# A change to a kernel

A Trainium2 kernel in raw Bass. Each change is traced through the code before it is run; then its result is given, and at the end why.

## The inputs

From the reference program:

~~~python
kernel_name = 'mk_sandwich_d2_jaxref_r8_0c69f5'
~~~

The reference program's inputs, by name, type and shape:

~~~text
L0_attn_u: float32 [2, 2048, 128]
L0_attn_in_proj_w: float32 [642, 128]
L0_attn_conv_w: float32 [384, 4]
L0_attn_conv_b: float32 [384]
L0_attn_dt_bias: float32 [2]
L0_attn_A_log: float32 [2]
L0_attn_D: float32 [2]
L0_attn_rms_w: float32 [256]
L0_attn_out_w: float32 [128, 256]
L0_ffn_Wg: float32 [128, 12]
L0_ffn_Wup: float32 [12, 128, 512]
L0_ffn_bup: float32 [12, 512]
L0_ffn_Wdown: float32 [12, 512, 128]
L0_ffn_bdown: float32 [12, 128]
L1_attn_ig_w: float32 [8, 16, 16]
L1_attn_ig_b: float32 [8, 16]
L1_attn_ag_w: float32 [8, 16, 16]
L1_attn_ag_b: float32 [8, 16]
L1_attn_a_param: float32 [128]
L1_ffn_w_router: float32 [128]
L1_ffn_W_qkv: float32 [384, 128]
L1_ffn_W_out: float32 [128, 128]
L1_ffn_g1: float32 [128]
L1_ffn_g2: float32 [128]
L1_ffn_W1: float32 [341, 128]
L1_ffn_W2: float32 [341, 128]
L1_ffn_W3: float32 [128, 341]
~~~

## The kernel

This version passes the check below. Parts that the changes do not touch are left out, as marked.

~~~python
from contextlib import ExitStack
# ... lines 2 to 8 stand in the diff
P = 128
BATCH, SEQ, D = 2, 2048, 128
TOKENS = BATCH * SEQ
TILES = TOKENS // P
BT = SEQ // P
GT = 4
GW = GT * P
GROUPS = TILES // GT
# ... lines 17 to 31 stand in the diff
    at, out = 0, {}
    for name, n in cols:
        out[name] = (at, at + n)
        at += n
# ... lines 36 to 42 stand in the diff
        def sem(name):
            return ctx.enter_context(nc.semaphore(name))
# ... lines 45 to 52 stand in the diff
        ones = sb("ones", [P, P])
        zeros = sb("zeros", [P, 1])
        st6 = sb("st6", [P, TILES * 6])
        MN = sb("MN", [P, TILES])
# ... lines 57 to 70 left out
        def wm(name, lo=0, hi=None, rows=P):
            a, b = MIXER_AT[name]
            return WM[0:rows, a + lo:(a + hi if hi is not None else b)]
        def wl(name, lo=0, hi=None, rows=P):
            a, b = LATER_AT[name]
            return WL[0:rows, a + lo:(a + hi if hi is not None else b)]
# ... lines 77 to 83 stand in the diff
        cv = [[carve(GW) for _ in range(3)] for _ in range(2)]
        sg = [carve(GW) for _ in range(2)]
        xc = [[carve(GW) for _ in range(3)] for _ in range(2)]
        sigz = [[carve(GW) for _ in range(2)] for _ in range(2)]
# ... lines 88 to 121 stand in the diff
        i8g = sb("i8g", [BATCH, CAP], U32)
        idx = sb("idx", [P, 1], U32)
        hmask = sb("hmask", [P, AH])
        amask = sb("amask", [P, P])
# ... lines 126 to 145 left out
        PB = [ctx.enter_context(nc.psum_tensor(f"PB{i}", [P, 512], F32)) for i in range(8)]
        IN, XP, SP, OP = PB[0], PB[1], PB[4], PB[7]
# ... lines 148 to 150 left out
        s_apart = sem("s_apart")
        s_u = sem("s_u")
        s_wm = sem("s_wm")
        s_wl = sem("s_wl")
        s_const = sem("s_const")
        s_cstep = sem("s_cstep")
# ... lines 157 to 160 left out
        s_xn = sem("s_xn")
        s_tr = sem("s_tr")
        s_T = sem("s_T")
# ... lines 164 to 167 left out
        s_zero = sem("s_zero")
# ... lines 169 to 190 left out
        s_oev = sem("s_oev")
        s_res = sem("s_res")
        s_X = sem("s_X")
        s_lg = sem("s_lg")
# ... lines 195 to 210 stand in the diff
        s_1a = sem("s_1a")
        s_mu = sem("s_mu")
        s_xg = sem("s_xg")
        s_h = sem("s_h")
# ... lines 215 to 225 left out
        s_x3 = sem("s_x3")
        s_gat = sem("s_gat")
        s_sca = sem("s_sca")
        s_pd = sem("s_pd")
# ... lines 230 to 235 stand in the diff
            eng.sem_inc(s_apart, 1)
        def cols(t, start, n):
# ... lines 238 to 243 stand in the diff
            for g in range(GROUPS):
                sp.dma_start(X[:, g * GW:(g + 1) * GW].rearrange("p (t d) -> p t d", t=GT), uv[g]).then_inc(s_u, 16)
# ... lines 246 to 255 stand in the diff
                for g in range(BG):
                    sp.wait_ge(s_xc, b * 12 + 3 * g + 3)
                    sp.sem_inc(s_apart, 1)
                    if g >= 2:
                        sp.wait_ge(s_CE, b * 16 + GT * (g - 1))
                        sp.sem_inc(s_apart, 1)
                        sp.wait_ge(s_g, b * 16 + GT * (g - 1))
                        sp.sem_inc(s_apart, 1)
                    if g >= 1:
                        sp.wait_ge(s_c0, b * 64 + 16 * g)
                        sp.sem_inc(s_apart, 1)
# ... lines 267 to 279 stand in the diff
            sp.dma_start(row[:, :].rearrange("b (t p) -> b t p", p=P), sc32[:, :]).then_inc(s_row, 16)
            ov = out.rearrange("(g t p) d -> g p t d", t=GT, p=P)
            for g in range(GROUPS):
                sp.wait_ge(s_fin, g + 1)
                sp.dma_start(ov[g], A[:, g * GW:(g + 1) * GW].rearrange("p (t d) -> p t d", t=GT)).then_inc(s_st, 16)
            sp.wait_ge(s_tk, 25)
            sp.dma_start(idx[:, :], i8g[:, :]).then_inc(s_idx, 16)
            sp.wait_ge(s_st, 16 * GROUPS)
            sp.wait_ge(s_sca, 16)
        @block.gpsimd
        def _(pool):
            pool.memset(ident[:, :], 0.0).then_inc(s_cstep, 1)
            pool.memset(ones[:, :], 1.0).then_inc(s_const, 1)
# ... lines 293 to 319 stand in the diff
                def make_diag(k):
                    if k >= 2:
                        pool.wait_ge(s_dec, b * 16 + k - 1)
                    dk = decay[:, bass.ds(b * 32 + 2 * k, 2)]
                    pool.tensor_tensor(diag[k % 2][:, :, :], ident[:, :].unsqueeze(1).broadcast_to([P, HEADS, P]),
                                       dk.unsqueeze(2).broadcast_to([P, HEADS, P]), ALU.mult).then_inc(s_diag, 1)
# ... lines 326 to 332 left out
                def decayed_c(k):
# ... lines 334 to 339 left out
                    pool.tensor_tensor(CE[k % 2][:, :, :], c.unsqueeze(1).broadcast_to([NS, HEADS, P]),
                                       EB[k % 2][:, :, :], ALU.mult).then_inc(s_CE, 1)
# ... lines 342 to 347 left out
                for k in range(BT):
                    g, c = divmod(k, GT)
                    if k + 2 < BT:
                        make_diag(k + 2)
                    if k + 1 < BT:
                        decayed_c(k + 1)
                    if c < 3 and g + 1 < BG:
# ... lines 355 to 360 stand in the diff
                pool.tensor_tensor(G[0][:, a:z], T[:, a:z], G[0][:, a:z], ALU.mult).then_inc(s_xg, 1)
            rw = wl("router").unsqueeze(1).broadcast_to([P, BT, D])
            for b in range(BATCH):
                pool.wait_ge(s_xn, 8 * N_NORM + 4 * (b + 1))
                a, z = b * SEQ, (b + 1) * SEQ
                pool.tensor_tensor(G[1][:, a:z].rearrange("p (t d) -> p t d", d=D),
                                   NX[:, a:z].rearrange("p (t d) -> p t d", d=D), rw, ALU.mult).then_inc(s_wx, 1)
            pool.wait_ge(s_idx, 16)
            pool.wait_ge(s_x3, 16)
            pool.indirect_dma_start(XS[:, :], None, x3_dram, bass.IndirectOffsetOnAxis(idx[:, :], 0)).then_inc(s_gat, 16)
            pool.wait_ge(s_vd, 9)
            pool.wait_ge(s_st, 16 * GROUPS)
            pool.indirect_dma_start(out, bass.IndirectOffsetOnAxis(idx[:, :], 0), PR[:, :], None).then_inc(s_sca, 16)
        @block.vector
        def _(v):
# ... lines 376 to 378 left out
            def step(ins):
                ins.then_inc(s_dve, 1)
                link[0] += 1
            def settle():
                v.wait_ge(s_dve, link[0])
# ... lines 384 to 388 left out
            def stats(src, eps):
                with v.Fori(0, GROUPS) as g:
                    for t in range(GT):
                        v.bn_stats(st6[:, bass.ds(g * GT * 6 + t * 6, 6)], cols(src, g * GW + t * D, D)).then_inc(s_stat, 1)
# ... lines 393 to 417 left out
            def residual(e):
                with v.Fori(0, GROUPS) as g:
                    for t in range(GT):
                        a = cols(A, g * GW + t * D, D)
                        v.tensor_scalar(a, a, MN[:, bass.ds(g * GT + t, 1)], RS[:, bass.ds(g * GT + t, 1)],
                                        ALU.subtract, ALU.mult).then_inc(s_res, 1)
                v.wait_ge(s_res, TILES * (e + 1))
                with v.Fori(0, GROUPS) as g:
                    x = cols(X, g * GW, GW)
                    v.tensor_tensor(x, x, cols(A, g * GW, GW), ALU.add).then_inc(s_X, 1)
                v.wait_ge(s_X, GROUPS * (e + 1))
            v.wait_ge(s_u, 16 * GROUPS)
# ... lines 430 to 442 left out
            v.tensor_scalar(dt2[:, :], dt1[:, :], 1.0, None, ALU.add).then_inc(s_sp, 1)
# ... lines 444 to 456 left out
            step(v.tensor_tensor(dt3[:, :], dt3[:, :], dt0[:, :], ALU.add))
            v.wait_ge(s_spa, 3)
            settle()
            step(v.tensor_scalar(lru_c[:, :], dt3[:, N2:NT], -8.0, None, ALU.mult))
            step(v.tensor_scalar(lru_c2[:, :], dt3[:, N2:NT], -16.0, None, ALU.mult))
            v.scalar_tensor_tensor(dt2[:, 0:N2].rearrange("p (t h) -> p t h", h=2),
# ... lines 463 to 469 stand in the diff
                    n = 3 * g + j
                    v.wait_ge(s_ev, b * 20 + 5 * g + j + 1)
                    if g >= 2:
                        v.wait_ge(s_xc, b * 12 + n - 5)
                    o = cv[g % 2][j]
                    for k in range(TAPS):
                        i = xin[j][:, g * GW + k:g * GW + k + GW]
                        w = wm("conv_w", 4 * j + k, 4 * j + k + 1)
                        if k == 0:
                            v.tensor_scalar(o, i, w, wm("conv_b", j, j + 1), ALU.mult, ALU.add).then_inc(s_conv, 1)
                        else:
                            v.wait_ge(s_conv, b * 48 + 4 * n + k)
                            v.scalar_tensor_tensor(o, i, w, o, ALU.mult, ALU.add).then_inc(s_conv, 1)
                def front(k):
# ... lines 484 to 488 left out
                    for h in range(HEADS):
                        v.tensor_tensor_scan(LB[q][:, h, :], dec[:, h, :], ident[:, :], 0.0, ALU.mult, ALU.add).then_inc(s_L, 1)
# ... lines 491 to 493 left out
                    for h in range(HEADS):
                        v.tensor_tensor_scan(EB[q][:, h, :], dec[0:NS, h, :], zeros[0:NS, :].broadcast_to([NS, P]),
                                             1.0, ALU.mult, ALU.add).then_inc(s_E, 1)
# ... lines 497 to 502 left out
                    v.tensor_tensor(BW[q][:, :, :], LB[q][:, :, P - 1:P].broadcast_to([P, HEADS, NS]),
                                    gp[:, 0:NS].unsqueeze(1).broadcast_to([P, HEADS, NS]), ALU.mult).then_inc(s_Bw, 1)
# ... lines 505 to 544 left out
                v.sem_inc(s_rows, 1)
            v.wait_ge(s_oev, TILES)
            v.tensor_scalar(ssq[:, :], ssq[:, :], 1.0 / DI, RMS_EPS, ALU.mult, ALU.add).then_inc(s_var, 1)
# ... lines 548 to 555 left out
            v.tensor_scalar(VR[:, :], VR[:, :], LN_EPS, None, ALU.add).then_inc(s_var, 1)
# ... lines 557 to 570 left out
            tw3 = tw[:, :].rearrange("p (t k) -> p t k", k=TOPK)
            v.tensor_tensor(tw3, t8[:, :, 0:TOPK], t8[:, :, 0:1].broadcast_to([P, TILES, TOPK]), ALU.subtract).then_inc(s_ex, 1)
# ... lines 573 to 575 left out
            step(v.tensor_reduce(tsum[:, :], tw3, AX.X, ALU.add))
            settle()
            step(v.reciprocal(tsum[:, :], tsum[:, :]))
            settle()
# ... lines 580 to 608 stand in the diff
            residual(1)
            norm(2)
            v.wait_ge(s_T, 3 * GROUPS)
            for b in range(BATCH):
                a, z = b * SEQ, (b + 1) * SEQ
# ... lines 614 to 635 left out
            v.wait_ge(s_he, GROUPS)
# ... lines 637 to 646 left out
            v.sem_inc(s_sc, 1)
# ... lines 648 to 734 left out
        def _(act):
# ... lines 736 to 755 left out
            with act.Fori(0, BATCH) as b:
                def evict_in(g, j):
                    n = 5 * g + j
                    act.wait_ge(s_in, b * 20 + n + 1)
                    src = IN[:, :]
# ... lines 761 to 772 left out
                def evict_x(k):
# ... lines 774 to 777 left out
                    act.copy(XT[q][:, :], XP[:, 0:DI]).then_inc(s_xt, 1)
                def evict_out(g, c):
                    k = g * GT + c
                    act.wait_ge(s_out, b * 16 + k + 1)
                    act.sem_inc(s_apart, 1)
                    act.copy(A[:, bass.ds(b * SEQ + k * D, D)], OP[:, 0:D])
                    act.copy(ssq[:, bass.ds(b * BT + k, 1)], OP[:, D:D + 1]).then_inc(s_oev, 1)
# ... lines 785 to 811 left out
                act.wait_ge(s_oev, b * 16 + BT)
                act.sem_inc(s_rows, 1)
            sqrt(SD[:, :], ssq[:, :])
            sqrt(SD[:, :], VR[:, :])
            sqrt(SD[:, :], VR[:, :])
# ... lines 817 to 841 stand in the diff
            act.wait_ge(s_T, 3 * GROUPS)
            for g in range(GROUPS):
                a, z = g * GW, (g + 1) * GW
                for i in range(2):
                    act.wait_ge(s_gt, 2 * g + i + 1)
                    act.activation(G[i][:, a:z], PB[2 + 2 * (g % 2) + i][:, :], ACT.Sigmoid,
                                   bias=wl("ig_b" if i == 0 else "ag_b")).then_inc(s_gs, 1)
            act.wait_ge(s_gs, 2 * GROUPS)
# ... lines 850 to 857 left out
            for g in range(GROUPS):
                act.wait_ge(s_ht, g + 1)
                act.copy(A[:, g * GW:(g + 1) * GW], PB[g % 2][:, :]).then_inc(s_he, 1)
# ... lines 861 to 863 left out
            act.copy(sc32[:, :], PB[2][0:TILES, 0:P]).then_inc(s_sce, 1)
# ... lines 865 to 868 left out
            act.activation(hT[:, :], PB[0][:, 0:P], ACT.Copy, scale=wl("g1")).then_inc(s_ad, 1)
            act.wait_ge(s_pd, 2)
            act.copy(qT[:, :], PB[1][:, 0:P]).then_inc(s_ad, 1)
            act.wait_ge(s_pd, 3)
            act.copy(kT[:, :], PB[2][:, 0:P]).then_inc(s_ad, 1)
            act.wait_ge(s_pd, 4)
            act.copy(vv[:, :], PB[3][:, 0:P]).then_inc(s_ad, 1)
            act.wait_ge(s_vd, 3)
            act.activation(SM, SM, ACT.Exp, scale=float(HD) ** -0.5).then_inc(s_ad, 1)
            for i in range(4):
                act.wait_ge(s_pd, 8 + i + 1)
                act.copy(PT[:, i * 512:(i + 1) * 512], PB[i][:, :]).then_inc(s_ad, 1)
            act.wait_ge(s_pd, 14)
            act.copy(OT[:, :], PB[5][:, 0:P]).then_inc(s_ad, 1)
            sqrt(c1[1][:, 1:2], c1[0][:, 5:6])
            act.wait_ge(s_pd, 16)
            act.activation(hT[:, :], PB[0][:, 0:P], ACT.Copy, scale=wl("g2")).then_inc(s_ad, 1)
# ... lines 886 to 890 left out
        def _(pe):
            def transposes(r):
                for g in range(GROUPS):
                    pe.wait_ge(s_xn, r * GROUPS + g + 1)
                    if g >= 2:
                        pe.wait_ge(s_T, r * GROUPS + g - 1)
# ... lines 897 to 903 stand in the diff
            for t in range(TILES):
                i = pe.matmul(PB[2][:, 2 * t:2 * t + 2], T[:, t * P:(t + 1) * P], wm("win", 640, 642), start=True, stop=True)
            i.then_inc(s_dtp, 1)
            pe.wait_ge(s_sp, 1)
            pe.sem_inc(s_rows, 1)
            with pe.Fori(0, BATCH) as b:
# ... lines 910 to 916 left out
                def front(k):
# ... lines 918 to 933 left out
                    pe.transpose(FR[q][:, 256:256 + NS], xc[g % 2][2][0:NS, tok], ident[0:NS, 0:NS]).then_inc(s_g, 1)
# ... lines 935 to 982 left out
                pe.wait_ge(s_out, b * 16 + BT)
                pe.sem_inc(s_rows, 1)
            transposes(1)
            pe.wait_ge(s_wl, 16)
            pe.wait_ge(s_T, 2 * GROUPS)
# ... lines 988 to 1038 stand in the diff
                if g >= 2:
                    pe.wait_ge(s_gs, 2 * (g - 1))
                for i, w in enumerate(("ig", "ag")):
                    pe.matmul(PB[2 + 2 * (g % 2) + i][:, :], wl(w), T[:, g * GW:(g + 1) * GW], start=True, stop=True).then_inc(s_gt, 1)
            for g in range(GROUPS):
                pe.wait_ge(s_h, g // BG + 1)
# ... lines 1045 to 1052 left out
            pe.transpose(PB[2][0:TILES, 0:P], sc[:, :], ident[:, :]).then_inc(s_sct, 1)
            pe.wait_ge(s_vd, 1)
            pe.transpose(PB[0][:, 0:P], HN[:, :], ident[:, :]).then_inc(s_pd, 1)
            pe.wait_ge(s_ad, 1)
            pe.matmul(PB[1][:, 0:P], wl("wqkv", 0, D), hT[:, :], start=True, stop=True).then_inc(s_pd, 1)
            pe.matmul(PB[2][:, 0:P], wl("wqkv", D, 2 * D), hT[:, :], start=True, stop=True).then_inc(s_pd, 1)
            pe.matmul(PB[3][:, 0:P], hT[:, :], wl("wqkv", 2 * D, 3 * D), start=True, stop=True).then_inc(s_pd, 1)
# ... lines 1060 to 1075 left out
            pe.transpose(PB[5][:, 0:P], O[:, :], ident[:, :]).then_inc(s_pd, 1)
            pe.wait_ge(s_ad, 10)
            pe.matmul(PB[5][:, 0:D], OT[:, :], wl("wo"), start=True, stop=True).then_inc(s_pd, 1)
            pe.wait_ge(s_vd, 5)
            pe.transpose(PB[0][:, 0:P], HN[:, :], ident[:, :]).then_inc(s_pd, 1)
            pe.wait_ge(s_ad, 11)
            at = [0, 128, 256]
# ... lines 1083 to 1092 left out
def kernel(**inputs):
# ... lines 1094 to 1097 left out
    def rows(a, n=P):
        return np.broadcast_to(a.reshape(1, -1), (n, a.size))
    def pad(a):
        z = np.zeros((P, a.shape[1]), np.float32)
        z[:a.shape[0]] = a
        return z
    def block_diagonal(w):
        n = w.shape[1]
        z = np.zeros((P, P), np.float32)
        for h in range(w.shape[0]):
            z[h * n:(h + 1) * n, h * n:(h + 1) * n] = w[h]
        return z
    win = f["L0_attn_in_proj_w"].T
    conv_w = f["L0_attn_conv_w"].reshape(3, P, TAPS).transpose(1, 0, 2).reshape(P, 12)
    mixer = {
        "win": win, "wout": f["L0_attn_out_w"].T.reshape(2, P, D).transpose(1, 0, 2).reshape(P, 2 * D),
        "conv_w": conv_w, "conv_b": f["L0_attn_conv_b"].reshape(3, P).T, "rms_w": f["L0_attn_rms_w"].reshape(2, P).T,
        "dt_bias": rows(f["L0_attn_dt_bias"]), "a_log": rows(f["L0_attn_A_log"]), "d_skip": rows(f["L0_attn_D"]),
        "a_param": f["L1_attn_a_param"].reshape(P, 1),
# ... lines 1117 to 1124 stand in the diff
        "w1": f["L1_ffn_W1"].T, "w2": f["L1_ffn_W2"].T,
        "w3": np.concatenate([pad(w3[128 * i:128 * i + n]) for i, n in enumerate(FC)], axis=1),
    }
    arrays = {
        "u": f["L0_attn_u"].reshape(TOKENS, D),
        "mixer_w": np.concatenate([mixer[n] for n, _ in MIXER_COLS], axis=1),
# ... lines 1131 to 1136 stand in the diff
    args = [nc.dram_tensor(k, a.shape, F32, kind="ExternalInput").ap() for k, a in arrays.items()]
    out = nc.dram_tensor("out", (TOKENS, D), F32, kind="ExternalOutput").ap()
    build(nc, *args, out)
    r = run_bass_kernel_spmd(nc, [arrays], core_ids=[0])
    return r.results[0]["out"].reshape(BATCH, SEQ, D)
~~~

## The check

Each version is built for the chip and then run in the instruction-level simulator with its race detector on. The run must end, and the outputs must be finite and agree with the reference within bounds. A version can fail by a data race, a semaphore race, a deadlock, NaN or inf, wrong values, a read of memory that it has not written, or a refusal by the build. The simulator fills memory that was never written with NaN and refuses most reads of bytes that still belong to an earlier tile.

## Change 1, to the kernel above

~~~diff
--- before.py
+++ after.py
@@ -2,7 +2,9 @@
 import concourse.bass as bass
 from concourse import mybir
 F32 = mybir.dt.float32
+F32R = mybir.dt.float32r
 U32 = mybir.dt.uint32
+I32 = mybir.dt.int32
 ALU = mybir.AluOpType
 ACT = mybir.ActivationFunctionType
 AX = mybir.AxisListType
@@ -17,15 +19,19 @@
 BG = BT // GT
 HEADS, NS, DI = 2, 64, 256
 TAPS = 4
+RING = 4
 E, HID, TOPK = 12, 512, 3
 HC = HID // P
+HT_ = (TOPK * SEQ + E * (P - 1)) // P
+HT_ += -HT_ % RING
+ST_ = 2 * HT_
 CAP, AH, HD = 64, 16, 8
 DFF = 341
 FC = [128, 128, 85]
 LN_EPS, RMS_EPS, FF_EPS = 1e-5, 1e-5, 1e-6
 MIXER_COLS = [("win", 642), ("wout", 256), ("conv_w", 12), ("conv_b", 3), ("rms_w", 2),
               ("dt_bias", 2), ("a_log", 2), ("d_skip", 2), ("a_param", 1)]
-LATER_COLS = [("gate", E), ("bup", E * HC), ("bdown", D), ("ig", P), ("ag", P), ("ig_b", 1), ("ag_b", 1),
+LATER_COLS = [("gate", E), ("ig", P), ("ag", P), ("ig_b", 1), ("ag_b", 1),
               ("router", D), ("wqkv", 3 * D), ("wo", D), ("g1", 1), ("g2", 1), ("w1", DFF), ("w2", DFF),
               ("w3", 3 * D)]
 def columns(cols):
@@ -36,7 +42,7 @@
     return out, at
 MIXER_AT, MIXER_N = columns(MIXER_COLS)
 LATER_AT, LATER_N = columns(LATER_COLS)
-def build(nc, u, mixer_w, later_w, wup, wdown, out):
+def build(nc, u, mixer_w, later_w, wup, wdown, bup, bdown, out):
     with ExitStack() as ctx:
         def sb(name, shape, dt=F32):
             return ctx.enter_context(nc.sbuf_tensor(name, shape, dt))
@@ -45,8 +51,8 @@
         X = sb("X", [P, TILES * D])
         A = sb("A", [P, TILES * D])
         T = sb("T", [P, TOKENS])
-        F = sb("F", [P, 5 * TOKENS + 64])
-        NX = F[:, 0:TOKENS]
+        F = sb("F", [P, 6 * TOKENS])
+        NX = A
         WM = sb("WM", [P, MIXER_N])
         WL = sb("WL", [P, LATER_N])
         ident = sb("ident", [P, P])
@@ -77,7 +83,7 @@
         at = [0]
         def carve(n):
             at[0] += n
-            assert at[0] <= 5 * TOKENS + 64
+            assert at[0] <= 6 * TOKENS
             return F[:, at[0] - n:at[0]]
         XW = SEQ + TAPS - 1
         xin = [carve(XW) for _ in range(3)]
@@ -88,34 +94,69 @@
         Y = [carve(GW) for _ in range(2)]
         YSQ = [carve(GW) for _ in range(2)]
         YF = [carve(GW) for _ in range(2)]
-        C0 = [sb(f"C0_{i}", [NS, GW]) for i in range(2)]
-        diag = [sb(f"diag{i}", [P, HEADS, P]) for i in range(2)]
-        LB = [sb(f"LB{i}", [P, HEADS, P]) for i in range(2)]
-        EB = [sb(f"EB{i}", [NS, HEADS, P]) for i in range(2)]
-        MB = [sb(f"MB{i}", [P, HEADS, P]) for i in range(2)]
-        BW = [sb(f"BW{i}", [P, HEADS, NS]) for i in range(2)]
-        CE = [sb(f"CE{i}", [NS, HEADS, P]) for i in range(2)]
-        XT = [sb(f"XT{i}", [P, DI]) for i in range(2)]
-        ST = [sb(f"ST{i}", [NS, DI]) for i in range(2)]
-        cwT = F[0:E, TOKENS:2 * TOKENS]
-        HB = [F[:, (2 + i) * TOKENS // 2 + TOKENS:(3 + i) * TOKENS // 2 + TOKENS] for i in range(2)]
-        wu = [sb(f"wu{i}", [P, HID]) for i in range(2)]
-        wd = [sb(f"wd{i}", [P, HC * D]) for i in range(2)]
+        def carve3(a, b, rows=P):
+            return carve(a * b)[0:rows, :].rearrange("p (a b) -> p a b", a=a)
+        C0 = [carve(GW)[0:NS, :] for _ in range(2)]
+        diag = [carve3(HEADS, P) for _ in range(2)]
+        LB = [carve3(HEADS, P) for _ in range(2)]
+        EB = [carve3(HEADS, P, NS) for _ in range(2)]
+        MB = [carve3(HEADS, P) for _ in range(2)]
+        BW = [carve3(HEADS, NS) for _ in range(2)]
+        CE = [carve3(HEADS, P, NS) for _ in range(2)]
+        XT = [carve(DI) for _ in range(2)]
+        ST = [carve(DI)[0:NS, :] for _ in range(2)]
+        WU = F[:, 0:E * HID]
+        WD = F[:, E * HID:2 * E * HID]
+        RG = F[:, 2 * E * HID:2 * E * HID + TOPK * TOKENS]
         LG = sb("LG", [P, TILES * E])
+        route_at = [6 * TOKENS]
+        def route(n):
+            route_at[0] -= n
+            return F[:, route_at[0]:route_at[0] + n]
         top8 = sb("top8", [P, TILES * 8])
         sel8 = sb("sel8", [P, TILES * 8], U32)
         self_ = sb("sel_f", [P, TILES * 8])
         tw = sb("tw", [P, TILES * TOPK])
         tsum = sb("tsum", [P, TILES])
         iotaE = sb("iotaE", [P, E])
-        oh = [sb(f"oh{i}", [P, TILES * E]) for i in range(TOPK)]
-        CW = sb("CW", [P, TILES * E])
+        oh = [route(E * TILES) for _ in range(TOPK)]
+        MK = route(E * TILES)
+        PI = route(E * TILES)
+        PO = route(E * TILES)
+        OP_ = route(E * TILES)
+        segE = sb("segE", [P, E * TILES])
+        segB = sb("segB", [P, 2 * E])
+        TCf = sb("TCf", [P, 2 * E])
+        TCi = sb("TCi", [P, 2 * E], I32)
+        BT0 = sb("BT0", [P, 2 * E])
+        BS = sb("BS", [P, 2 * E])
+        posf = sb("posf", [P, TOPK * TILES])
+        posu = sb("posu", [P, TOPK * TILES], U32)
+        iotaJ = sb("iotaJ", [P, HT_])
+        GE = route(HT_ * E)
+        etf = sb("etf", [P, ST_])
+        eti = sb("eti", [P, ST_], I32)
+        pidx = sb("pidx", [2 * 32, 1])
+        SEL = sb("SEL", [2 * 32, ST_])
+        upper = sb("upper", [P, P])
+        biasr = sb("biasr", [2 * 32, HID + D])
+        biash = sb("biash", [2 * 32, HID + D], F32R)
+        biast = sb("biast", [2 * 32, HID + D])
+        SELB = [sb(f"SELB{i}", [2 * 32, P], F32R) for i in range(RING)]
+        zt = sb("zt", [P, 512])
+        XG = [sb(f"XG{i}", [P, D]) for i in range(RING)]
+        XGT = [sb(f"XGT{i}", [P, P]) for i in range(2)]
+        WUB = [sb(f"WUB{i}", [P, HID]) for i in range(2)]
+        HB = [sb(f"HB{i}", [P, HID]) for i in range(2)]
+        YT = [sb(f"YT{i}", [P, D]) for i in range(RING)]
+        slots_x = nc.dram_tensor("slots_x", [ST_ * P, D], F32, kind="Internal").ap()
+        slots_y = nc.dram_tensor("slots_y", [ST_ * P, D], F32, kind="Internal").ap()
         G = [F[:, i * TOKENS:(i + 1) * TOKENS] for i in range(4)]
         PW = SEQ + 1
         CP = F[:, 4 * TOKENS:4 * TOKENS + BATCH * PW]
         sc = sb("sc", [P, TILES])
         sc32 = sb("sc32", [TILES, P])
-        row = sb("row", [BATCH, SEQ])
+        row = F[0:BATCH, 5 * TOKENS + BATCH:5 * TOKENS + BATCH + SEQ]
         v8 = sb("v8", [BATCH, CAP])
         i8 = sb("i8", [BATCH, CAP], U32)
         rowoff = sb("rowoff", [BATCH, 1])
@@ -195,16 +236,27 @@
         s_top = sem("s_top")
         s_ex = sem("s_ex")
         s_exd = sem("s_exd")
-        s_cw = sem("s_cw")
-        s_cwt = sem("s_cwt")
-        s_cwe = sem("s_cwe")
-        s_bd = sem("s_bd")
-        s_bde = sem("s_bde")
-        s_we = [sem(f"s_we{i}") for i in range(2)]
+        s_wup = sem("s_wup")
+        s_bias = sem("s_bias")
+        s_bh = sem("s_bh")
+        s_mk = sem("s_mk")
+        s_rk = sem("s_rk")
+        s_pos = sem("s_pos")
+        s_et = sem("s_et")
+        s_zf = sem("s_zf")
+        s_sx = [sem(f"s_sx{h}") for h in range(2)]
+        s_xl = [sem(f"s_xl{i}") for i in range(RING)]
+        s_ys = [sem(f"s_ys{i}") for i in range(RING)]
+        s_xp = sem("s_xp")
+        s_xe = sem("s_xe")
         s_up = sem("s_up")
         s_gl = sem("s_gl")
+        s_wb = sem("s_wb")
         s_dn = sem("s_dn")
-        s_acc = sem("s_acc")
+        s_ye = sem("s_ye")
+        s_rg0 = sem("s_rg0")
+        s_rg1 = [sem(f"s_rg1_{g}") for g in range(BG)]
+        s_cmb = sem("s_cmb")
         s_gt = sem("s_gt")
         s_gs = sem("s_gs")
         s_aa = sem("s_aa")
@@ -230,6 +282,19 @@
         s_vd = sem("s_vd")
         s_ad = sem("s_ad")
         s_rows = sem("s_rows")
+        QS = ST_ // RING
+        def tile(q, j):
+            return q * RING + j, j % RING, q + j // RING
+        def since(n, least=1):
+            return n >= least if isinstance(n, int) else True
+        def pipeline(eng, step):
+            for i in range(RING):
+                step(0, i)
+            with eng.Fori(1, QS - 1) as q:
+                for i in range(RING):
+                    step(q, i)
+            for i in range(RING):
+                step(QS - 1, i)
         block = ctx.enter_context(nc.Block())
         def row_begins(eng, b):
             eng.wait_ge(s_rows, b * 5 + 5)
@@ -238,6 +303,7 @@
             return t[:, bass.ds(start, n)]
         FILL = [[(1, 1)], [(1, 2)], [(1, 3)], [(1, 4), (2, 0)]]
         N_NORM = 3
+        N_CONST = 15
         @block.sync
         def _(sp):
             uv = u.rearrange("(g t p) d -> g p t d", t=GT, p=P)
@@ -246,10 +312,14 @@
                 if g == 3:
                     sp.dma_start(WM[:, :], mixer_w).then_inc(s_wm, 16)
             sp.dma_start(WL[:, :], later_w).then_inc(s_wl, 16)
-            def load_expert(e, i):
-                sp.dma_start(wu[i][:, :], wup[bass.ds(e, 1)].rearrange("e p n -> (e p) n")).then_inc(s_we[i], 16)
-                sp.dma_start(wd[i][:, :], wdown[bass.ds(e, 1)].rearrange("e p n -> (e p) n")).then_inc(s_we[i], 16)
-            load_expert(0, 0)
+            sp.wait_ge(s_const, N_CONST)
+            for h in range(2):
+                sp.dma_start(slots_x[h * HT_ * P:(h + 1) * HT_ * P, :].rearrange("(p n) d -> p (n d)", p=P)
+                             .rearrange("p (a b) -> p a b", b=512),
+                             zt[:, :].unsqueeze(1).broadcast_to([P, HT_ * D // 512, 512])).then_inc(s_zf, 16)
+            for q in range(2):
+                sp.dma_start(biasr[32 * q:32 * q + E, 0:HID], bup).then_inc(s_bias, 16)
+                sp.dma_start(biasr[32 * q:32 * q + E, HID:HID + D], bdown).then_inc(s_bias, 16)
             sp.sem_inc(s_rows, 1)
             with sp.Fori(0, BATCH) as b:
                 row_begins(sp, b)
@@ -267,13 +337,29 @@
                     sp.dma_start(C0[g % 2][:, :], xc[g % 2][2][NS:2 * NS, :]).then_inc(s_c0, 16)
                 sp.wait_ge(s_c0, b * 64 + 16 * BG)
                 sp.sem_inc(s_rows, 1)
-            with sp.Fori(0, E // 2 - 1) as j:
-                for i in range(2):
-                    sp.wait_ge(s_dn, j * 64 + 32 * i + 1)
+            sp.wait_ge(s_X, 1)
+            for e in range(0, E, 3):
+                sp.dma_start(WU[:, e * HID:(e + 3) * HID].rearrange("p (e n) -> p e n", e=3),
+                             wup[e:e + 3].rearrange("e p n -> p e n")).then_inc(s_wup, 16)
+                sp.dma_start(WD[:, e * HID:(e + 3) * HID].rearrange("p (e n) -> p e n", e=3),
+                             wdown[e:e + 3].rearrange("e p n -> p e n")).then_inc(s_wup, 16)
+            def load_slots(q, j):
+                n, i, _ = tile(q, j)
+                if since(n, RING):
+                    sp.wait_ge(s_xp, n - RING + 1)
                     sp.sem_inc(s_apart, 1)
-                    load_expert(j * 2 + i + 1, 1 - i)
-            sp.wait_ge(s_dn, (E - 2) * 32 + 1)
-            load_expert(E - 1, 1)
+                src = slots_x[n * P:(n + 1) * P, :] if isinstance(n, int) else slots_x[bass.ds(n * P, P), :]
+                sp.dma_start(XG[i][:, :], src).then_inc(s_xl[i], 16)
+            sp.wait_ge(s_sx[0], 16 * TOPK * BT)
+            for i in range(RING):
+                load_slots(0, i)
+            with sp.Fori(1, QS // 2) as q:
+                for i in range(RING):
+                    load_slots(q, i)
+            sp.wait_ge(s_sx[1], 16 * TOPK * BT)
+            with sp.Fori(QS // 2, QS) as q:
+                for i in range(RING):
+                    load_slots(q, i)
             sp.wait_ge(s_X, 8 * 3)
             sp.dma_start(x3_dram.rearrange("(t p) d -> p t d", p=P), X[:, :].rearrange("p (t d) -> p t d", t=TILES)).then_inc(s_x3, 16)
             sp.wait_ge(s_sce, 1)
@@ -293,27 +379,42 @@
             pool.memset(zeros[:, :], 0.0).then_inc(s_const, 1)
             pool.memset(hmask[:, :], 1.0).then_inc(s_cstep, 1)
             pool.memset(amask[:, :], 0.0).then_inc(s_cstep, 1)
-            pool.wait_ge(s_cstep, 3)
+            pool.memset(upper[:, :], 1.0).then_inc(s_cstep, 1)
+            pool.memset(segE[:, :], 1.0).then_inc(s_cstep, 1)
+            pool.memset(segB[:, :], 1.0).then_inc(s_cstep, 1)
+            pool.memset(zt[:, :], 0.0).then_inc(s_const, 1)
+            pool.memset(biasr[:, :], 0.0).then_inc(s_const, 1)
+            pool.wait_ge(s_cstep, 6)
             pool.affine_select(out=ident[:, :], in_=ident[:, :], compare_op=ALU.not_equal, fill=1.0, base=0,
                                pattern=[[-1, P]], channel_multiplier=1).then_inc(s_const, 1)
             pool.affine_select(out=hmask[:, :], in_=hmask[:, :], compare_op=ALU.is_ge, fill=0.0, base=0,
                                pattern=[[-HD, AH]], channel_multiplier=1).then_inc(s_cstep, 1)
             pool.affine_select(out=amask[:, :], in_=amask[:, :], compare_op=ALU.is_ge, fill=-1e30, base=0,
                                pattern=[[-1, P]], channel_multiplier=1).then_inc(s_cstep, 1)
-            pool.wait_ge(s_cstep, 5)
+            pool.affine_select(out=upper[:, :], in_=upper[:, :], compare_op=ALU.is_gt, fill=0.0, base=0,
+                               pattern=[[1, P]], channel_multiplier=-1).then_inc(s_const, 1)
+            pool.memset(segE[:, :].rearrange("p (s t) -> p s t", t=BT)[:, :, 0:1], 0.0).then_inc(s_const, 1)
+            pool.memset(segB[:, :].rearrange("p (h e) -> p h e", h=2)[:, :, 0:1], 0.0).then_inc(s_const, 1)
+            pool.iota(iotaJ[:, :], pattern=[[1, HT_]], base=0, channel_multiplier=0,
+                      allow_small_or_imprecise_dtypes=True).then_inc(s_const, 1)
+            pool.wait_ge(s_cstep, 8)
             pool.affine_select(out=hmask[:, :], in_=hmask[:, :], compare_op=ALU.is_ge, fill=0.0, base=HD - 1,
                                pattern=[[HD, AH]], channel_multiplier=-1).then_inc(s_const, 1)
-            pool.wait_ge(s_const, 4)
+            pool.wait_ge(s_const, 10)
             pool.memset(amask[CAP:P, 0:CAP], -1e30).then_inc(s_const, 1)
-            pool.wait_ge(s_const, 5)
+            pool.wait_ge(s_const, 11)
             pool.iota(iotaE[:, :], pattern=[[1, E]], base=0, channel_multiplier=0,
                       allow_small_or_imprecise_dtypes=True).then_inc(s_const, 1)
             pool.iota(rowoff[:, :], pattern=[[1, 1]], base=0, channel_multiplier=SEQ,
                       allow_small_or_imprecise_dtypes=True).then_inc(s_const, 1)
-            pool.wait_ge(s_T, GROUPS)
+            for q in range(2):
+                pool.wait_ge(s_const, 13 + q)
+                pool.iota(pidx[32 * q:32 * q + 32, :], pattern=[[1, 1]], base=0, channel_multiplier=1,
+                          allow_small_or_imprecise_dtypes=True).then_inc(s_const, 1)
+            pool.wait_ge(s_const, N_CONST)
             for j in range(3):
                 pool.memset(xin[j][:, 0:TAPS - 1], 0.0).then_inc(s_zero, 1)
-            pool.wait_ge(s_const, 7)
+            pool.wait_ge(s_const, N_CONST)
             pool.wait_ge(s_decay, 1)
             pool.sem_inc(s_rows, 1)
             with pool.Fori(0, BATCH) as b:
@@ -355,6 +456,24 @@
                         silu(g + 1, c)
                 pool.wait_ge(s_CE, b * 16 + BT)
                 pool.sem_inc(s_rows, 1)
+            pool.wait_ge(s_xn, 2 * GROUPS)
+            pool.wait_ge(s_pos, 1)
+            pool.wait_ge(s_zf, 32)
+            for h in range(2):
+                for t in range(h * BT, (h + 1) * BT):
+                    for k in range(TOPK):
+                        c = k * TILES + t
+                        pool.indirect_dma_start(slots_x, bass.IndirectOffsetOnAxis(posu[:, c:c + 1], 0),
+                                                NX[:, t * D:(t + 1) * D], None).then_inc(s_sx[h], 16)
+            for h in range(2):
+                for i in range(RING):
+                    pool.wait_ge(s_ys[i], 16 * (h + 1) * HT_ // RING)
+                for t in range(h * BT, (h + 1) * BT):
+                    done = s_rg0 if h == 0 else s_rg1[t // GT - BG]
+                    for k in range(TOPK):
+                        c = k * TILES + t
+                        pool.indirect_dma_start(RG[:, (t * TOPK + k) * D:(t * TOPK + k + 1) * D], None, slots_y[0:(h + 1) * HT_ * P, :],
+                                                bass.IndirectOffsetOnAxis(posu[:, c:c + 1], 0)).then_inc(done, 16)
             for b in range(BATCH):
                 pool.wait_ge(s_gs, 8 * (b + 1))
                 a, z = b * SEQ, (b + 1) * SEQ
@@ -463,7 +582,7 @@
                                    dt3[:, 0:N2].rearrange("p (t h) -> p t h", h=2), -1.0,
                                    negA[:, :].unsqueeze(1).broadcast_to([P, TILES, 2]), ALU.mult, ALU.mult).then_inc(s_sp, 1)
             v.wait_ge(s_zero, 3)
-            v.wait_ge(s_const, 7)
+            v.wait_ge(s_const, N_CONST)
             v.sem_inc(s_rows, 1)
             with v.Fori(0, BATCH) as b:
                 def conv(g, j):
@@ -580,29 +699,101 @@
             step(v.tensor_tensor(tw3, tw3, tsum[:, :].unsqueeze(2).broadcast_to([P, TILES, TOPK]), ALU.mult))
             s8 = self_[:, :].rearrange("p (t k) -> p t k", k=8)
             for k in range(TOPK):
-                step(v.tensor_tensor(oh[k][:, :].rearrange("p (t e) -> p t e", e=E),
-                                     iotaE[:, :].unsqueeze(1).broadcast_to([P, TILES, E]),
-                                     s8[:, :, k:k + 1].broadcast_to([P, TILES, E]), ALU.is_equal))
+                step(v.tensor_tensor(oh[k][:, :].rearrange("p (e t) -> p e t", e=E),
+                                     iotaE[:, :].unsqueeze(2).broadcast_to([P, E, TILES]),
+                                     s8[:, :, k:k + 1].rearrange("p t k -> p k t").broadcast_to([P, E, TILES]), ALU.is_equal))
+            settle()
+            step(v.tensor_tensor(MK[:, :], oh[0][:, :], oh[1][:, :], ALU.add))
+            settle()
+            v.tensor_tensor(MK[:, :], MK[:, :], oh[2][:, :], ALU.add).then_inc(s_mk, 1)
+            NEC = E * TILES
+            v.wait_ge(s_rk, 1)
+            step(v.tensor_tensor_scan(PI[:, :], segE[:, :], PB[3][:, 0:NEC], 0.0, ALU.mult, ALU.add))
+            settle()
+            step(v.tensor_tensor(PO[:, :], PI[:, :], PB[3][:, 0:NEC], ALU.subtract))
+            n_e = PI[:, :].rearrange("p (e h t) -> p h e t", e=E, h=2)[:, :, :, BT - 1]
+            step(v.tensor_scalar(TCi[:, :].rearrange("p (h e) -> p h e", h=2), n_e, 1.0 / P,
+                                 127.0 / P - 0.5 + 1.0 / 256, ALU.mult, ALU.add))
+            settle()
+            step(v.tensor_copy(TCf[:, :], TCi[:, :]))
+            step(v.tensor_tensor(PO[:, :], PO[:, :], PB[2][:, 0:NEC], ALU.add))
+            settle()
+            step(v.tensor_tensor_scan(BT0[:, :], segB[:, :], TCf[:, :], 0.0, ALU.mult, ALU.add))
+            settle()
+            step(v.tensor_tensor(BT0[:, :], BT0[:, :], TCf[:, :], ALU.subtract))
+            settle()
+            for h in range(2):
+                hs = slice(h * E, (h + 1) * E)
+                step(v.tensor_scalar(BS[:, hs], BT0[:, hs], float(P), float(h * HT_ * P), ALU.mult, ALU.add))
+            settle()
+            for h in range(2):
+                po = PO[:, :].rearrange("p (e h t) -> p e h t", e=E, h=2)[:, :, h, :]
+                step(v.tensor_tensor(po, po, BS[:, h * E:(h + 1) * E].unsqueeze(2).broadcast_to([P, E, BT]), ALU.add))
             settle()
             for k in range(TOPK):
-                o3 = oh[k][:, :].rearrange("p (t e) -> p t e", e=E)
-                step(v.tensor_tensor(o3, o3, tw3[:, :, k:k + 1].broadcast_to([P, TILES, E]), ALU.mult))
-            settle()
-            step(v.tensor_tensor(CW[:, :], oh[0][:, :], oh[1][:, :], ALU.add))
-            settle()
-            v.tensor_tensor(CW[:, :], CW[:, :], oh[2][:, :], ALU.add).then_inc(s_cw, 1)
-            v.wait_ge(s_cw, 1)
-            v.wait_ge(s_bde, GROUPS)
-            v.sem_inc(s_acc, 1)
-            with v.Fori(0, E) as e:
-                with v.Fori(0, GROUPS) as g:
-                    for t in range(GT):
-                        v.wait_ge(s_dn, e * 32 + g * 4 + t + 2)
-                        v.wait_ge(s_acc, e * 32 + 1)
-                        a = cols(A, g * GW + t * D, D)
-                        v.scalar_tensor_tensor(a, PB[4 + t][:, 0:D], CW[:, bass.ds(g * (GT * E) + t * E + e, 1)],
-                                               a, ALU.mult, ALU.add).then_inc(s_acc, 1)
-            v.wait_ge(s_acc, E * TILES + 1)
+                step(v.tensor_tensor(OP_[:, :], oh[k][:, :], PO[:, :], ALU.mult))
+                settle()
+                step(v.tensor_reduce(posf[:, k * TILES:(k + 1) * TILES], OP_[:, :].rearrange("p (e t) -> p t e", e=E),
+                                     AX.X, ALU.add))
+                settle()
+            v.tensor_copy(posu[:, :], posf[:, :]).then_inc(s_pos, 1)
+            for h in range(2):
+                ge = GE[:, :].rearrange("p (j e) -> p j e", e=E)
+                step(v.tensor_tensor(ge, iotaJ[:, :].unsqueeze(2).broadcast_to([P, HT_, E]),
+                                     BT0[:, h * E:(h + 1) * E].unsqueeze(1).broadcast_to([P, HT_, E]), ALU.is_ge))
+                settle()
+                step(v.tensor_reduce(etf[:, h * HT_:(h + 1) * HT_], ge, AX.X, ALU.add))
+                settle()
+            step(v.tensor_scalar(etf[:, :], etf[:, :], -1.0, None, ALU.add))
+            settle()
+            v.tensor_copy(eti[:, :], etf[:, :]).then_inc(s_et, 1)
+            step(v.tensor_scalar(SEL[:, :], etf[0:64, :], pidx[:, :], None, ALU.is_equal))
+            v.wait_ge(s_bias, 64)
+            step(v.tensor_copy(biash[:, :], biasr[:, :]))
+            settle()
+            step(v.tensor_copy(biast[32:64, :], biash[32:64, :].bitcast(F32)))
+            settle()
+            v.tensor_tensor(biash[32:64, :], biasr[32:64, :], biast[32:64, :], ALU.subtract).then_inc(s_bh, 1)
+            settle()
+            def evict_slots(q, j):
+                n, i, _ = tile(q, j)
+                v.wait_ge(s_xp, n + 1)
+                if since(n - 1):
+                    v.wait_ge(s_up, n - 1)
+                v.tensor_copy(XGT[i % 2][:, :], PB[i % 2][:, 0:P]).then_inc(s_xe, 1)
+                if since(n - 3):
+                    v.wait_ge(s_dn, n - 3)
+                col = SEL[:, n:n + 1] if isinstance(n, int) else SEL[:, bass.ds(n, 1)]
+                v.tensor_copy(SELB[i][:, :], col.broadcast_to([64, P])).then_inc(s_xe, 1)
+            def evict_result(q, j):
+                n, i, turn = tile(q, j)
+                v.wait_ge(s_dn, n + 1)
+                if since(turn):
+                    v.wait_ge(s_ys[i], turn * 16)
+                v.tensor_copy(YT[i][:, :], PB[6 + i % 2][:, 0:D]).then_inc(s_ye, 1)
+            def dve_step(q, i):
+                if not (isinstance(q, int) and q * RING + i + 2 >= ST_):
+                    evict_slots(q, i + 2)
+                evict_result(q, i)
+            evict_slots(0, 0)
+            evict_slots(0, 1)
+            pipeline(v, dve_step)
+            tw3 = tw[:, :].rearrange("p (t k) -> p t k", k=TOPK)
+            for g in range(GROUPS):
+                if g < BG:
+                    v.wait_ge(s_rg0, 16 * TOPK * BT)
+                else:
+                    v.wait_ge(s_rg1[g - BG], 16 * TOPK * GT)
+                for k in range(TOPK):
+                    for t in range(g * GT, (g + 1) * GT):
+                        r = RG[:, (t * TOPK + k) * D:(t * TOPK + k + 1) * D]
+                        a, w = A[:, t * D:(t + 1) * D], tw3[:, t, k:k + 1]
+                        if k == 0:
+                            v.tensor_scalar(a, r, w, None, ALU.mult).then_inc(s_cmb, 1)
+                        else:
+                            v.wait_ge(s_cmb, g * GT * TOPK + (k - 1) * GT + t % GT + 1)
+                            v.scalar_tensor_tensor(a, r, w, a, ALU.mult, ALU.add).then_inc(s_cmb, 1)
+            v.wait_ge(s_cmb, TILES * TOPK)
             stats(A, LN_EPS)
             to_root()
             root(SD[:, :], RS[:, :])
@@ -817,25 +1008,41 @@
             evict_T(1)
             act.wait_ge(s_ex, 1)
             act.activation(tw[:, :], tw[:, :], ACT.Exp).then_inc(s_exd, 1)
-            for g in range(GROUPS):
-                act.wait_ge(s_cwt, g + 1)
-                act.copy(cwT[:, g * GW:(g + 1) * GW], PB[g % 2][0:E, :]).then_inc(s_cwe, 1)
-            for g in range(GROUPS):
-                act.wait_ge(s_bd, g + 1)
-                act.copy(A[:, g * GW:(g + 1) * GW], PB[2 + g % 2][:, :]).then_inc(s_bde, 1)
-            act.wait_ge(s_wl, 16)
-            act.sem_inc(s_gl, 1)
-            with act.Fori(0, E) as e:
-                with act.Fori(0, GROUPS // 2) as q:
-                    for i in range(2):
-                        for c in range(HC):
-                            n = i * HC + c
-                            act.wait_ge(s_up, e * 32 + q * 8 + n + 1)
-                            if c == 0:
-                                act.wait_ge(s_dn, e * 32 + q * 8 + 1)
-                            act.sem_inc(s_apart, 1)
-                            act.activation(HB[i][:, c * GW:(c + 1) * GW], PB[c][:, :], ACT.Gelu,
-                                           bias=WL[:, bass.ds(e * HC + (LATER_AT["bup"][0] + c), 1)]).then_inc(s_gl, 1)
+            act.wait_ge(s_et, 1)
+            act.wait_ge(s_wup, 16 * 8)
+            def fetch_up_weights(q, j):
+                n, i, _ = tile(q, j)
+                if since(n - 1):
+                    act.wait_ge(s_up, n - 1)
+                    act.sem_inc(s_apart, 1)
+                src = eti[0:1, n:n + 1] if isinstance(n, int) else eti[0:1, bass.ds(n, 1)]
+                e = act.value_load(src, min_val=0, max_val=E - 1)
+                act.activation(WUB[i % 2][:, :], WU[:, bass.ds(e * HID, HID)], ACT.Copy).then_inc(s_wb, 1)
+            def gelu(q, j):
+                n, i, _ = tile(q, j)
+                act.wait_ge(s_up, n + 1)
+                if since(n - 1):
+                    act.wait_ge(s_dn, n - 1)
+                act.activation(HB[i % 2][:, :], PB[2 + i % 2][:, :], ACT.Gelu).then_inc(s_gl, 1)
+            def store(q, j):
+                n, i, _ = tile(q, j)
+                act.wait_ge(s_ye, n + 1)
+                act.sem_inc(s_apart, 1)
+                dst = slots_y[n * P:(n + 1) * P, :] if isinstance(n, int) else slots_y[bass.ds(n * P, P), :]
+                act.dma_start(dst, YT[i][:, :]).then_inc(s_ys[i], 16)
+            def act_step(q, i):
+                n = q * RING + i
+                if not (isinstance(n, int) and n + 2 >= ST_):
+                    fetch_up_weights(q, i + 2)
+                if not (isinstance(n, int) and n + 1 >= ST_):
+                    gelu(q, i + 1)
+                if since(n):
+                    store(q, i - 1)
+            fetch_up_weights(0, 0)
+            fetch_up_weights(0, 1)
+            gelu(0, 0)
+            pipeline(act, act_step)
+            store(QS - 1, RING - 1)
             sqrt(SD[:, :], VR[:, :])
             sqrt(SD[:, :], VR[:, :])
             evict_T(2)
@@ -897,7 +1104,7 @@
                     for t in range(GT):
                         i = pe.transpose(PB[g % 2][:, t * P:(t + 1) * P], NX[:, g * GW + t * D:g * GW + (t + 1) * D], ident[:, :])
                     i.then_inc(s_tr, 1)
-            pe.wait_ge(s_const, 3)
+            pe.wait_ge(s_const, N_CONST)
             transposes(0)
             pe.wait_ge(s_wm, 16)
             pe.wait_ge(s_T, GROUPS)
@@ -988,51 +1195,53 @@
             for t in range(TILES):
                 i = pe.matmul(PB[2][:, E * t:E * t + E], T[:, t * P:(t + 1) * P], wl("gate"), start=True, stop=True)
             i.then_inc(s_lg, 1)
-            pe.wait_ge(s_cw, 1)
-            for g in range(GROUPS):
-                if g >= 2:
-                    pe.wait_ge(s_cwe, g - 1)
-                for t in range(GT):
-                    k = g * GT + t
-                    i = pe.transpose(PB[g % 2][0:E, t * P:(t + 1) * P], CW[:, E * k:E * k + E], ident[:, :])
-                i.then_inc(s_cwt, 1)
-            for g in range(GROUPS):
-                pe.wait_ge(s_cwe, g + 1)
-                if g >= 2:
-                    pe.wait_ge(s_bde, g - 1)
-                for t in range(GT):
-                    k = g * GT + t
-                    i = pe.matmul(PB[2 + g % 2][:, t * P:(t + 1) * P], cwT[:, k * P:(k + 1) * P], wl("bdown", rows=E),
-                                  start=True, stop=True)
-                i.then_inc(s_bd, 1)
-            pe.wait_ge(s_bde, GROUPS)
-            pe.sem_inc(s_dn, 1)
-            with pe.Fori(0, E // 2) as j:
-                for p in range(2):
-                    pe.wait_ge(s_we[p], j * 32 + 32)
-                    pe.sem_inc(s_apart, 1)
-                    with pe.Fori(0, GROUPS // 2) as q:
-                        for i in range(2):
-                            for c in range(HC):
-                                n = i * HC + c
-                                if i == 0:
-                                    if c == 0:
-                                        pe.wait_ge(s_gl, j * 64 + p * 32 + q * 8 + 1)
-                                else:
-                                    pe.wait_ge(s_gl, j * 64 + p * 32 + q * 8 + n - 2)
-                                pe.matmul(PB[c][:, :], wu[p][:, c * P:(c + 1) * P], T[:, bass.ds(q * (2 * GW) + i * GW, GW)],
-                                          start=True, stop=True).then_inc(s_up, 1)
-                        for i in range(2):
-                            pe.wait_ge(s_gl, j * 64 + p * 32 + q * 8 + 4 * i + 5)
-                            for t in range(GT):
-                                if i == 0:
-                                    pe.wait_ge(s_acc, j * 64 + p * 32 + q * 8 + 1)
-                                else:
-                                    pe.wait_ge(s_acc, j * 64 + p * 32 + q * 8 + t + 2)
-                                for c in range(HC):
-                                    ins = pe.matmul(PB[4 + t][:, 0:D], HB[i][:, c * GW + t * P:c * GW + (t + 1) * P],
-                                                    wd[p][:, c * D:(c + 1) * D], start=(c == 0), stop=(c == HC - 1))
-                                ins.then_inc(s_dn, 1)
+            pe.wait_ge(s_mk, 1)
+            pe.matmul(PB[2][:, 0:E * TILES], upper[:, :], MK[:, :], start=True, stop=True)
+            pe.matmul(PB[3][:, 0:E * TILES], ones[:, :], MK[:, :], start=True, stop=True).then_inc(s_rk, 1)
+            def transpose_slots(q, j):
+                n, i, turn = tile(q, j)
+                pe.wait_ge(s_xl[i], turn * 16 + 16)
+                if since(n - 1):
+                    pe.wait_ge(s_xe, 2 * n - 2)
+                pe.transpose(PB[i % 2][:, 0:P], XG[i][:, :], ident[:, :]).then_inc(s_xp, 1)
+            def project_up(q, j):
+                n, i, _ = tile(q, j)
+                pe.wait_ge(s_xe, 2 * n + 2)
+                pe.wait_ge(s_wb, n + 1)
+                if since(n - 1):
+                    pe.wait_ge(s_gl, n - 1)
+                for c in range(HC):
+                    b = PB[2 + i % 2][:, c * P:(c + 1) * P]
+                    pe.matmul(b, biash[:, c * P:(c + 1) * P], SELB[i][:, :], start=True, stop=False)
+                    m = pe.matmul(b, WUB[i % 2][:, c * P:(c + 1) * P], XGT[i % 2][:, :], start=False, stop=True)
+                m.then_inc(s_up, 1)
+            def project_down(q, j):
+                n, i, _ = tile(q, j)
+                src = eti[0:1, n:n + 1] if isinstance(n, int) else eti[0:1, bass.ds(n, 1)]
+                e = pe.value_load(src, min_val=0, max_val=E - 1)
+                pe.wait_ge(s_gl, n + 1)
+                if since(n - 1):
+                    pe.wait_ge(s_ye, n - 1)
+                b = PB[6 + i % 2][:, 0:D]
+                pe.matmul(b, SELB[i][:, :], biash[:, HID:HID + D], start=True, stop=False)
+                for c in range(HC):
+                    m = pe.matmul(b, HB[i % 2][:, c * P:(c + 1) * P], WD[:, bass.ds(e * HID + c * D, D)],
+                                  start=False, stop=(c == HC - 1))
+                m.then_inc(s_dn, 1)
+            def pe_step(q, i):
+                n = q * RING + i
+                if not (isinstance(n, int) and n + 2 >= ST_):
+                    transpose_slots(q, i + 2)
+                if not (isinstance(n, int) and n + 1 >= ST_):
+                    project_up(q, i + 1)
+                project_down(q, i)
+            pe.wait_ge(s_et, 1)
+            pe.wait_ge(s_bh, 1)
+            pe.wait_ge(s_wup, 16 * 8)
+            transpose_slots(0, 0)
+            transpose_slots(0, 1)
+            project_up(0, 0)
+            pipeline(pe, pe_step)
             transposes(2)
             for g in range(GROUPS):
                 pe.wait_ge(s_T, 2 * GROUPS + g + 1)
@@ -1117,8 +1326,7 @@
     }
     w3 = f["L1_ffn_W3"].T
     later = {
-        "gate": f["L0_ffn_Wg"], "bup": f["L0_ffn_bup"].reshape(E, HC, P).transpose(2, 0, 1).reshape(P, E * HC),
-        "bdown": pad(f["L0_ffn_bdown"]), "ig": block_diagonal(f["L1_attn_ig_w"]), "ag": block_diagonal(f["L1_attn_ag_w"]),
+        "gate": f["L0_ffn_Wg"], "ig": block_diagonal(f["L1_attn_ig_w"]), "ag": block_diagonal(f["L1_attn_ag_w"]),
         "ig_b": f["L1_attn_ig_b"].reshape(P, 1), "ag_b": f["L1_attn_ag_b"].reshape(P, 1),
         "router": rows(f["L1_ffn_w_router"]), "wqkv": f["L1_ffn_W_qkv"].T, "wo": f["L1_ffn_W_out"].T,
         "g1": f["L1_ffn_g1"].reshape(P, 1), "g2": f["L1_ffn_g2"].reshape(P, 1),
@@ -1131,6 +1339,8 @@
         "later_w": np.concatenate([later[n] for n, _ in LATER_COLS], axis=1),
         "wup": f["L0_ffn_Wup"],
         "wdown": f["L0_ffn_Wdown"].reshape(E, HC, P, D).transpose(0, 2, 1, 3).reshape(E, P, HC * D),
+        "bup": f["L0_ffn_bup"],
+        "bdown": f["L0_ffn_bdown"],
     }
     arrays = {k: np.ascontiguousarray(a) for k, a in arrays.items()}
     nc = bacc.Bacc("TRN2", target_bir_lowering=False, num_devices=1)
~~~

### Trace

1. Hunks in order.
- Constants: RING=4, HT_, ST_; `bup`, `bdown` leave WL and become arguments.
- `F` grows to 6*TOKENS; `NX = A`; mixer scratch is carved from F; WU, WD, RG, route buffers and `row` alias F.
- About 28 semaphores are added, 8 removed; `tile`, `since`, `pipeline` are new.
- SP: zero fill, bias loads, WU/WD loads, slot loads. Pool: new constants, scatters, gathers.
- DVE: ranks, positions, slot evictions, combine. ACT: weight fetch, Gelu, stores. PE: PB[2]/PB[3] ranks, then transposes in PB[0/1], up in PB[2/3], down in PB[6/7].

2. Does the carve fit? xin 3*2051=6153, cv 3072, sg 1024, xc 3072, sigz 2048, Y/YSQ/YF 3072: 18441. C0 1024, diag, LB, EB, MB and CE 512 each, BW 256, XT and ST 512 each give 23305, below 24576.

3. HT_: (6144+1524)//128=59, rounded to 60; ST_=120, QS=30. At most 59 tiles per half are needed. The zero fill has 60*128/512=15 blocks per partition, exact.

4. SBUF. Added: F 16128 B and about 30068 B of small buffers. Removed: mixer scratch 19456, wu/wd 8192, oh/CW 6144, row 8192, WL 704, in all 42688. Net growth is 3508 B. The total cannot be formed, since lines 57-70 and 126-145 are left out.

5. Constants. On `s_const`: ones, zeros, zt, biasr, ident, upper, segE, segB, iotaJ and hmask reach 10; amask 11, iotaE 12, rowoff 13, pidx 14 and 15. `N_CONST = 15` agrees. `s_cstep` reaches 6 after the memsets and 8 after the two selects, as awaited. The removed Pool wait `pool.wait_ge(s_T, GROUPS)` protected NX in F from the xin memset; NX now sits in A.

6. Does A as NX clobber live data? In round 0, ACT writes A in `evict_out` only after output matmuls that follow the transposes. In round 1, `residual` ends with `v.wait_ge(s_X, ...)`, so A has been consumed. The combine overwrites A while scatters read it as source: half 0 completes at `s_sx[0]` 768, awaited by SP before the loads that lead to `s_rg0`; half 1 likewise through `s_sx[1]` to `s_rg1`. The final writes of A (lines 648-734) are not shown, so their order against Pool's last NX read stays open.

7. F reuse. `sp.wait_ge(s_X, 1)` follows DVE's wait for all `s_oev`, hence the whole mixer, before WU/WD (0..12287) are overwritten. Route buffers reach down to 24576-2688-720=21168, inside RG's upper half. Gathers come after stores, which follow `s_ye`, issued after GE and OP_ were settled. `row` starts at 20482, exactly where CP ends.

8. Routing maths. `upper` keeps j-p>0, so PB[2] is an exclusive rank; PB[3] holds totals. segE restarts the scan every 16 tiles, 24 segments. Tile count: n/128+127/128-0.5+1/256 lies within 0.497 of ceil(n/128), so rounding gives it; the Trainium skill does not say how the conversion rounds. BT0 becomes an exclusive scan in tiles; the count of starts <= j, minus 1, picks the last expert on a tie, which is the nonempty one, and stays at most 11. Each DVE read after a write has `settle()` between. Only one PSUM tensor input appears per VectorE instruction, as the Trainium skill's PSUM page requires.

9. Bias. Rows 0..11 carry the rounded bias, rows 32..43 the remainder; pidx holds 0..31 in both blocks, so SEL picks both. biasr is zero elsewhere, so no NaN enters. In `project_up` four groups share a bank; could the next `start=True` spoil an earlier sum? It clears bits of the bank, not data, as the PSUM page states, and each group is finished before the next opens.

10. Pipeline, tile by tile. Tile 0: no reuse waits. Tile 4: load waits s_xp 1, SELB[0] waits s_dn 1, transpose waits s_xe 6, which covers both copies of tile 2. Tile 60: up waits s_gl 59, so gelu 58 has released PB[2]; down waits s_ye 59, so result 58 has left PB[6]. Tile 119: step 119 skips the n+2 and n+1 parts on all engines, and `store(QS - 1, RING - 1)` writes the last tile. `store(q,-1)` gives slot 3 and n=4q-1, correct.

11. Deadlock? PE step n needs transpose n+2 (evictions of n), up n+1 (evictions of n+1 and weights n+1, both in step n-1), down n (gelu n, in ACT step n-1). DVE step n evicts n+2 after up n and transpose n+2, then result n. ACT gelu n+1 needs up n+1 and down n-1. Every dependence points to an earlier action, so there is no cycle.

12. DMA counts. s_xl[i] and s_ys[i] have one transfer in flight per slot, guarded by s_xp and `v.wait_ge(s_ys[i], turn * 16)`. s_sx, s_rg0, s_wup (8*16), s_bias (64) and s_zf (32) are awaited only at the full total; s_rg1 has one semaphore per group, 12 transfers, 192. The DMA page's rule against shared partial counts is kept.

13. Scatter h=1 runs while SP reads half 0 of slots_x. Is that a race? Positions of half 1 begin at `h * HT_ * P` = 7680, and the loads before `sp.wait_ge(s_sx[1], ...)` stop at row 7679. The bytes are disjoint, though the DMA names all of `slots_x`; a detector that used the whole operand would object. Gather 0 is limited to `slots_y[0:(h + 1) * HT_ * P, :]`, rows already stored.

14. Combine: the wait for (k-1,t) is g*12+(k-1)*4+t%4+1, which matches the increment order; the total is 96. The removed `act.wait_ge(s_wl, 16)` is covered through PE's own s_wl wait and s_gt. PE reaches PB[2..5] gates after s_gl 120.

15. Weighing: no certain fault appears in the printed lines. The riskiest new access is the half-1 scatter beside half-0 loads, closed by the row offset in BS together with the s_sx[1] wait. Unseen A writes and SBUF space remain. A pass is expected.

Verdict before the run: it passes the check (chance of passing: 73 in 100).

### Result

The version passed the check.

## Why change 1 passed

A near version failed with a data race:

~~~text
RaceCondition: Serialization hazard (Pool instruction with Q7 core 0 writing SBUF partitions 32-47 then Pool instruction with Q7 core 2 writing SBUF partitions 32-47): the earlier instruction is Pool instruction #28 and engine Pool is only synchronized with Pool instructions through #27 when the current instruction issues; two Q7 cores both reading, or both writing, the same 16 SBUF partitions at the same time can corrupt data and hang the Pool engine (seen on trn2 hardware). Make the Pool engine wait for the earlier instruction's completion before it issues the current one.
Earlier instruction:
[cut]
~~~

From that version to this one:

~~~diff
--- before.py
+++ after.py
@@ -412,4 +412,5 @@
                 pool.iota(pidx[32 * q:32 * q + 32, :], pattern=[[1, 1]], base=0, channel_multiplier=1,
                           allow_small_or_imprecise_dtypes=True).then_inc(s_const, 1)
+            pool.wait_ge(s_const, N_CONST)
             for j in range(3):
                 pool.memset(xin[j][:, 0:TAPS - 1], 0.0).then_inc(s_zero, 1)
@@ -472,5 +473,5 @@
                     for k in range(TOPK):
                         c = k * TILES + t
-                        pool.indirect_dma_start(RG[:, (t * TOPK + k) * D:(t * TOPK + k + 1) * D], None, slots_y,
+                        pool.indirect_dma_start(RG[:, (t * TOPK + k) * D:(t * TOPK + k + 1) * D], None, slots_y[0:(h + 1) * HT_ * P, :],
                                                 bass.IndirectOffsetOnAxis(posu[:, c:c + 1], 0)).then_inc(done, 16)
             for b in range(BATCH):
~~~

The place most easily broken is the new `pidx` fill. Its second trip writes `pidx[32 * q:32 * q + 32, :]` with q = 1, so the operand starts at partition 32. Pool's Q7 cores are counted from the operand's start, so core 0 writes partitions 32-47. The next compute instruction is `pool.memset(xin[j][:, 0:TAPS - 1], 0.0)`. It starts at partition 0, so core 2 writes 32-47. The buffers differ, but the partitions coincide.

The inserted `pool.wait_ge(s_const, N_CONST)` holds that memset until increment 15, which the second iota makes. The near version lacked it. Its last wait, for 14, covered only the first iota. The other N_CONST wait stands after the memsets, too late. The second changed line only narrows the gathers' source to `slots_y[0:(h + 1) * HT_ * P, :]`; the message shown does not concern it.

The message matches: core 0, then core 2, writing partitions 32-47. As shown, it is cut before it names the pair. #28 is likely the second iota, and the later instruction likely the first xin memset.

The deciding rule, that two cores must not both write the same 16 partitions at once, comes from the message, which cites trn2 hardware. The GPSIMD page adds that consecutive Pool instructions are no barrier between cores. The older partition-64 write, `pool.memset(amask[CAP:P, 0:CAP], -1e30)`, is followed by its own wait: 5 before the change, 11 now.

The trace in hindsight. Step 5 comes nearest: it counts `s_const` to 15 and finds `N_CONST = 15` agrees, but it does not ask which Q7 cores touch which partitions, so the wait that separates the near version from this one goes unexplained. Step 9 notes both pidx blocks, again without the start at partition 32. Step 15 names the half-1 scatter as the riskiest access, not this one.

The pass settles three doubts for the simulator: the build fits SBUF (step 4), the scatter naming all of `slots_x` beside half-0 loads was not refused (step 13), and the conversion rounding in step 8 gave accepted values. Steps 4 and 6 admit resting on left-out lines. Behaviour on a chip: not run.

To carry over. When a change adds a Pool compute instruction whose operand starts at a nonzero partition, count the Q7 cores from that start and check for a completion wait between it and any neighbouring Pool instruction in which another core writes the same 16 partitions, even in a different buffer.
